# A change to a kernel

A Trainium2 kernel in Tile. Each change is traced through the code before it is run; then its result is given, and at the end why.

## The inputs

From the reference program:

~~~python
kernel_name = 'mk_adj_ffn_d2_adj_256_032f1b'
~~~

The reference program's inputs, by name, type and shape:

~~~text
x: float32 [128, 64, 256]
adj: int32 [128, 64, 64]
L0_gnn_W: float32 [256, 256]
L0_gnn_a: float32 [512, 1]
L0_ffn_router_w: float32 [8, 256]
L0_ffn_w1: float32 [8, 256, 256]
L0_ffn_b1: float32 [8, 256]
L0_ffn_w2: float32 [8, 256, 256]
L0_ffn_b2: float32 [8, 256]
L1_gnn_W: float32 [256, 256]
L1_gnn_a: float32 [512, 1]
L1_ffn_Wg: float32 [256, 8]
L1_ffn_bg: float32 [8]
L1_ffn_bias: float32 [8]
L1_ffn_W1: float32 [8, 256, 512]
L1_ffn_b1: float32 [8, 512]
L1_ffn_W2: float32 [8, 512, 256]
L1_ffn_b2: float32 [8, 256]
~~~

## The kernel

This version passes the check below. Lines that stand in the diff are not repeated here, as marked.

~~~python
from contextlib import ExitStack
import concourse.bass as bass
import concourse.tile as tile
from concourse import mybir
from concourse.masks import make_identity, make_upper_triangular
from concourse._compat import with_exitstack
F32 = mybir.dt.float32
I32 = mybir.dt.int32
AF = mybir.ActivationFunctionType
# ... lines 10 to 15 stand in the diff
KD = D // P
E = 8
TT = 4
TB = TT * P
NEG_BIG = 9000000000000000.0
LN_EPS = 1e-5
ALPHA = 0.2
SL = 256
ST = SL // P
ROW = D + 2
META = D
@with_exitstack
def adj_ffn_kernel(
    ctx: ExitStack,
    tc: tile.TileContext,
    x: bass.AP,
    adj: bass.AP,
    gnn_w: list,
    gnn_a: list,
    router: list,
    w1: list,
    b1: list,
    w2: list,
    b2: list,
    bg: bass.AP,
    gbias: bass.AP,
    out: bass.AP,
):
    nc = tc.nc
    N = x.shape[0]
    NT = N // P
    NB = N // TB
    CAP = N + SL
    SB = 2 * TB // SL
    LAG = 2
    SF = SB * LAG + E - 1
    KS = (2 * LAG + 2) * SB // 2
    HC = [w.shape[2] // P for w in w1]
    O2 = [KD * h * P for h in HC]
    OB2 = [o + h * D for o, h in zip(O2, HC)]
    OB1 = [o + D for o in OB2]
    WC = [o + h for o, h in zip(OB1, HC)]
    const = ctx.enter_context(tc.tile_pool(name="const", bufs=1))
    work = ctx.enter_context(tc.tile_pool(name="work", bufs=3))
    small = ctx.enter_context(tc.tile_pool(name="small", bufs=2))
    slot = ctx.enter_context(tc.tile_pool(name="slot", bufs=2))
    ps_c = ctx.enter_context(tc.tile_pool(name="ps_c", bufs=2, space=bass.MemoryType.PSUM))
    ps_s = ctx.enter_context(tc.tile_pool(name="ps_s", bufs=1, space=bass.MemoryType.PSUM))
    x_t = x.rearrange("(b t p) d -> b p t d", t=TT, p=P)
    adj_t = adj.rearrange("(b t p) j -> b p t j", t=TT, p=P)
    out_t = out.rearrange("(b t p) d -> b p t d", t=TT, p=P)
    def dram(name, shape):
        return nc.dram_tensor(name, shape, F32, kind="Internal").ap()
    lists = [dram(f"lists{l}", (E * CAP + E * SL, ROW)) for l in range(2)]
    res = [dram(f"res{l}", (2 * N, D)) for l in range(2)]
    xres = [dram(f"xres{l}", (N, D)) for l in range(2)]
    bcat = [dram(f"bcat{l}", (E, P, D + HC[l])) for l in range(2)]
    res_t = [r.rearrange("(b t p k) d -> b p t (k d)", t=TT, p=P, k=2) for r in res]
    xres_t = [r.rearrange("(b t p) d -> b p t d", t=TT, p=P) for r in xres]
    ident = const.tile([P, P], F32, name="ident")
    make_identity(nc, ident)
    imod = const.tile([P, NG], F32, name="imod")
    nc.gpsimd.tensor_tensor(imod, ident[:, 0:NG], ident[:, NG : 2 * NG], ALU.add)
    same = const.tile([P, P], F32, name="same")
    nc.gpsimd.memset(same, 0.0)
    for g in range(2):
        r = slice(g * NG, (g + 1) * NG)
        nc.gpsimd.memset(same[r, r], 1.0)
    before = const.tile([P, P], F32, name="before")
    make_upper_triangular(nc, before, 1.0, diag=False)
    ones = const.tile([P, P], F32, name="ones")
    nc.gpsimd.memset(ones, 1.0)
    nhalf = const.tile([P, TT], F32, name="nhalf")
    nc.gpsimd.memset(nhalf, -0.5)
    order = const.tile([P, E], F32, name="order")
    eidx = const.tile([P, E + 1], F32, name="eidx")
    start = const.tile([P, E], F32, name="start")
    upto = const.tile([P, E, E], F32, name="upto")
    nc.gpsimd.memset(upto, 0.0)
    for e in range(E):
        nc.gpsimd.memset(order[:, e : e + 1], float(E - e))
        nc.gpsimd.memset(eidx[:, e : e + 1], float(e))
        nc.gpsimd.memset(start[:, e : e + 1], float(e * CAP))
        nc.gpsimd.memset(upto[:, e, 0 : e + 1], 1.0)
    nc.gpsimd.memset(eidx[:, E : E + 1], float(E))
    def counted(name, shape, pattern, base, mult):
        ti = const.tile(shape, I32, name=f"{name}_i")
        nc.gpsimd.iota(ti, pattern=pattern, base=base, channel_multiplier=mult)
        t = const.tile(shape, F32, name=name)
        nc.vector.tensor_copy(t, ti)
        return t
    token2 = counted("token2", [P, NT], [[2 * P, NT]], 0, 2)
    steps = counted("steps", [P, KS], [[SL, KS]], 0, 0)
    snum = counted("snum", [P, SF], [[1, SF]], 0, 0)
    pad = const.tile([P, ST, ROW], F32, name="pad")
    nc.gpsimd.memset(pad, 0.0)
    nc.gpsimd.memset(pad[:, :, META : META + 1], float(2 * N))
    nc.gpsimd.memset(pad[:, :, META + 1 : META + 2], -1.0)
    pT_bd = [const.tile([P, TT, P], F32, name=f"pT_bd{i}") for i in range(3)]
    for t in pT_bd:
        nc.gpsimd.memset(t, 0.0)
    gw = []
    for l in range(2):
        gw.append(const.tile([P, KD, D + 2], F32, name=f"gw{l}"))
        av = const.tile([P, KD, 2], F32, name=f"av{l}")
        nc.sync.dma_start(
            out=gw[l][:, :, 0:D], in_=gnn_w[l].rearrange("(k p) f -> p k f", p=P)
        )
        nc.sync.dma_start(out=av, in_=gnn_a[l])
        wt = work.tile([P, KD, D], F32, tag="xt", name=f"wt{l}", bufs=2)
        for o in range(KD):
            pt = ps_c.tile([P, D], F32, tag="a", name=f"pwt{l}_{o}")
            for k in range(KD):
                nc.tensor.transpose(
                    pt[:, k * P : (k + 1) * P], gw[l][:, k, o * P : (o + 1) * P], ident
                )
            nc.vector.tensor_copy(wt[:, o, :], pt)
        for k in range(KD):
            pa = ps_c.tile([P, 2], F32, tag="a", name=f"pa{l}_{k}")
            for o in range(KD):
                nc.tensor.matmul(
                    pa,
                    lhsT=wt[:, o, k * P : (k + 1) * P],
                    rhs=av[:, o, :],
                    start=(o == 0),
                    stop=(o == KD - 1),
                )
            nc.vector.tensor_copy(gw[l][:, k, D : D + 2], pa)
    rw = []
    for l in range(2):
        t = const.tile([P, KD, E], F32, name=f"rw{l}")
        nc.sync.dma_start(out=t, in_=router[l].rearrange("(k p) e -> p k e", p=P))
        rw.append(t)
    gb2 = const.tile([P, 2, E], F32, name="gb2")
# ... lines 150 to 181 stand in the diff
            nc.scalar.activation(
                outs(t), xb[:, t, :], AF.Identity, bias=nb[:, t : t + 1], scale=rs[:, t : t + 1]
            )
    def transposed(src, tag, ptag, name):
        xt = work.tile([P, KD, TB], F32, tag=tag, name=f"xt_{name}", bufs=2)
        for k in range(KD):
            pt = ps_c.tile([P, TB], F32, tag=ptag, name=f"pt_{name}_{k}")
            for t in range(TT):
                nc.tensor.transpose(
                    pt[:, t * P : (t + 1) * P], src[:, t, k * P : (k + 1) * P], ident
                )
            if k % 2 == 0:
                nc.vector.tensor_copy(xt[:, k, :], pt)
# ... lines 195 to 206 stand in the diff
            for k in range(KD):
                nc.tensor.matmul(
                    pw,
                    lhsT=xt[:, k, t * P : (t + 1) * P],
                    rhs=gw[l][:, k, :],
                    start=(k == 0),
                    stop=(k == KD - 1),
                )
            nc.scalar.copy(wh[:, t, :], pw)
        sm2 = work.tile([P, TT, NG], F32, tag="sm2", name=f"sm2_{name}")
        nc.vector.tensor_tensor(
            sm2,
            imod.unsqueeze(1).to_broadcast([P, TT, NG]),
# ... lines 220 to 225 stand in the diff
            pe,
            lhsT=ident,
            rhs=wh[:, :, D : D + 1].to_broadcast([P, TT, NG]),
            start=False,
            stop=True,
        )
        ee = work.tile([P, TT, NG], F32, tag="ee", name=f"ee_{name}")
        if l == 1:
            nc.scalar.copy(ee, pe)
            nc.vector.scalar_tensor_tensor(ee, ee, ALPHA, ee, ALU.mult, ALU.max)
            nc.vector.tensor_tensor(ee, ee, m, ALU.add)
        else:
            nc.vector.tensor_tensor(ee, pe, m, ALU.add)
        mx = small.tile([P, TT], F32, tag="emx", name=f"emx_{name}")
        nc.vector.tensor_reduce(mx, ee, AX.X, ALU.max, negate=True)
        sm = small.tile([P, TT], F32, tag="esm", name=f"esm_{name}")
        for t in range(TT):
            nc.scalar.activation(
# ... lines 244 to 274 stand in the diff
        nc.vector.tensor_reduce(mx, lg, AX.X, ALU.max)
        eq = small.tile([P, TT, E], F32, tag="eq", name=f"eq_{name}")
        nc.vector.tensor_tensor(
            eq, lg, mx.unsqueeze(2).to_broadcast([P, TT, E]), ALU.is_equal
        )
        nc.vector.tensor_tensor(
            eq, eq, order.unsqueeze(1).to_broadcast([P, TT, E]), ALU.mult
        )
        mo = small.tile([P, TT], F32, tag="mo", name=f"mo_{name}", bufs=4)
        nc.vector.tensor_reduce(mo, eq, AX.X, ALU.max)
        oh = small.tile([P, TT, E], F32, tag="oh", name=f"oh_{name}", bufs=4)
        nc.vector.tensor_tensor(
            oh, eq, mo.unsqueeze(2).to_broadcast([P, TT, E]), ALU.is_equal
        )
        return mx, mo, oh
    cs = [const.tile([P, NT, 2], F32, name=f"cs{l}") for l in range(2)]
    base = [start, start]
    done = [None, None]
    written = [[], []]
    def unordered(group, ins, keep=()):
        tc.declare_no_dep(
# ... lines 296 to 306 stand in the diff
                nc.tensor.matmul(
                    pl[:, t, :],
                    lhsT=tT[:, k, t * P : (t + 1) * P],
                    rhs=rw[l][:, k, :],
                    start=(k == 0),
                    stop=(k == KD - 1),
                )
# ... lines 314 to 330 stand in the diff
        nc.tensor.matmul(pn[:, 1, :], lhsT=ones, rhs=mf, start=True, stop=True)
        at = small.tile([P, TT + 1, E], F32, tag="at", name=f"at_{name}", bufs=3)
        nc.vector.tensor_copy(at[:, 0, :], base[l])
        for t in range(TT):
            nc.vector.tensor_tensor(
                at[:, t + 1, :], at[:, t, :], pn[:, 1, t * E : (t + 1) * E], ALU.add
            )
        base[l] = at[:, TT, :]
        ps = small.tile([P, TT, E], F32, tag="ps", name=f"ps_{name}")
        nc.vector.tensor_tensor(
            ps, pn[:, 0, :].rearrange("p (t e) -> p t e", e=E), at[:, 0:TT, :], ALU.add
        )
        pos = small.tile([P, 2, TT], F32, tag="pos", name=f"pos_{name}")
        for k, oh in enumerate((oh1, oh2)):
            nc.vector.tensor_tensor(oh, oh, ps, ALU.mult)
# ... lines 346 to 356 stand in the diff
                ins = nc.gpsimd.indirect_dma_start(
                    out=lists[l],
                    out_offset=bass.IndirectOffsetOnAxis(ap=ix[:, k, t : t + 1], axis=0),
                    in_=tn[:, t, :],
                    in_offset=None,
                )
# ... lines 363 to 376 stand in the diff
        wr = []
        for e in range(E):
            r = nc.values_load(
                bi[0:1, e : e + 1], engines=[SP], min_val=0, max_val=E * CAP - SL,
                skip_runtime_bounds_check_because="a list ends within its room",
            )
            ins = nc.sync.dma_start(
                out=lists[l][bass.ds(r, SL), :].rearrange("(t p) d -> p t d", p=P), in_=pad
            )
            unordered(f"lists{l}", ins)
            wr.append(ins)
        written[l].append(wr)
    def plan(l, name, n, last):
        if done[l] is None:
            du = small.tile([P, E + 1], F32, tag="du", name=f"du_{name}", bufs=3)
            nc.vector.tensor_scalar(du, eidx, float(CAP // SL), None, ALU.mult)
            done[l] = du
        lf = small.tile([P, E], F32, tag="lf", name=f"lf_{name}")
        nc.vector.scalar_tensor_tensor(lf, done[l][:, 0:E], -float(SL), base[l], ALU.mult, ALU.add)
        gt = small.tile([P, E, KS], F32, tag="gt", name=f"gt_{name}")
        if not last:
            nc.vector.tensor_scalar(lf, lf, float(SL - 1), None, ALU.subtract)
        nc.vector.tensor_tensor(
            gt,
            lf.unsqueeze(2).to_broadcast([P, E, KS]),
            steps.unsqueeze(1).to_broadcast([P, E, KS]),
            ALU.is_gt,
        )
        ns = small.tile([P, E], F32, tag="ns", name=f"ns_{name}")
        nc.vector.tensor_reduce(ns, gt, AX.X, ALU.add)
        cu = small.tile([P, E, E], F32, tag="cu", name=f"cu_{name}")
        nc.vector.tensor_tensor(cu, upto, ns.unsqueeze(1).to_broadcast([P, E, E]), ALU.mult)
        cum = small.tile([P, E], F32, tag="cum", name=f"cum_{name}")
        nc.vector.tensor_reduce(cum, cu, AX.X, ALU.add)
        ge = small.tile([P, SF, E + 1], F32, tag="ge", name=f"ge_{name}")
        nc.vector.tensor_tensor(
            ge[:, 0:n, 0:E],
            cum.unsqueeze(1).to_broadcast([P, n, E]),
            snum[:, 0:n].unsqueeze(2).to_broadcast([P, n, E]),
            ALU.is_le,
        )
        es = small.tile([P, SF], F32, tag="es", name=f"es_{name}", bufs=5)
        nc.vector.tensor_reduce(es[:, 0:n], ge[:, 0:n, 0:E], AX.X, ALU.add)
        pv = small.tile([P, E + 1], F32, tag="pv", name=f"pv_{name}")
        nc.vector.tensor_tensor(pv[:, 0:E], cum, ns, ALU.subtract)
        nc.vector.tensor_scalar(pv[:, E : E + 1], eidx[:, 0:1], float(SB * LAG), None, ALU.add)
        w = small.tile([P, E + 1], F32, tag="w", name=f"w_{name}")
        nc.vector.tensor_tensor(w, done[l], pv, ALU.subtract)
        nc.vector.tensor_tensor(
            ge[:, 0:n, :],
            eidx.unsqueeze(1).to_broadcast([P, n, E + 1]),
            es[:, 0:n].unsqueeze(2).to_broadcast([P, n, E + 1]),
            ALU.is_equal,
        )
        nc.vector.tensor_tensor(
            ge[:, 0:n, :], ge[:, 0:n, :], w.unsqueeze(1).to_broadcast([P, n, E + 1]), ALU.mult
        )
        us = small.tile([P, SF], F32, tag="us", name=f"us_{name}")
        nc.vector.tensor_reduce(us[:, 0:n], ge[:, 0:n, :], AX.X, ALU.add)
        tab = small.tile([P, 2, SF], I32, tag="tab", name=f"tab_{name}", bufs=5)
        nc.vector.tensor_tensor(tab[:, 0, 0:n], us[:, 0:n], snum[:, 0:n], ALU.add)
        nc.vector.tensor_scalar(tab[:, 1, 0:n], es[:, 0:n], float(E - 1), None, ALU.min)
        if not last:
            tk = small.tile([P, E], F32, tag="tk", name=f"tk_{name}")
            nc.vector.tensor_scalar(tk, pv[:, 0:E], -1.0, float(n), ALU.mult, ALU.add)
            nc.vector.scalar_tensor_tensor(tk, tk, 0.0, ns, ALU.max, ALU.min)
            du = small.tile([P, E + 1], F32, tag="du", name=f"du2_{name}", bufs=3)
            nc.vector.tensor_copy(du[:, E : E + 1], done[l][:, E : E + 1])
            nc.vector.tensor_tensor(du[:, 0:E], done[l][:, 0:E], tk, ALU.add)
            done[l] = du
        return es, tab, sum(written[l], [])
    def fetch(l, name, s, tab, filled):
        u = nc.values_load(
            tab[0:1, 0, s : s + 1], engines=[SP], min_val=0, max_val=(E * CAP + E * SL) // SL - 1,
            skip_runtime_bounds_check_because="the plan's units are within the lists",
        )
        xg = slot.tile([P, ST, ROW], F32, tag="xg", name=f"xg_{name}", bufs=8)
        ins = nc.sync.dma_start(
            out=xg, in_=lists[l][bass.ds(u * SL, SL), :].rearrange("(t p) d -> p t d", p=P)
# ... lines 456 to 538 stand in the diff
        if l == 0:
            nc.sync.dma_start(out=xs, in_=x_t[b])
        else:
            nc.sync.dma_start(out=xs, in_=xres_t[l - 1][b])
            yb = work.tile([P, TT, 2 * D], F32, tag="yb", name=f"yb{l}_{b}", bufs=2)
            nc.sync.dma_start(out=yb, in_=res_t[l - 1][b])
        if l < 2:
            ai = work.tile([P, TT, NG], I32, tag="adj", name=f"adj{l}_{b}")
            nc.sync.dma_start(out=ai, in_=adj_t[b])
        return xs, yb, ai
    def combine(l, b, xs, yb):
        for t in range(TT):
            for k in range(2):
                nc.vector.scalar_tensor_tensor(
                    xs[:, t, :],
                    yb[:, t, k * D : (k + 1) * D],
                    cs[l - 1][:, b * TT + t, k : k + 1],
                    xs[:, t, :],
# ... lines 557 to 622 stand in the diff
    from concourse.bass_utils import run_bass_kernel_spmd as _run
    a = {n: _np.ascontiguousarray(v) for n, v in inputs.items()}
    def laid(v):
        return _np.ascontiguousarray(v)
    def scores(v):
        return laid(v.reshape(2, KD, P).transpose(2, 1, 0))
    def hidden(v):
        return laid(v.reshape(E, -1, P).transpose(2, 0, 1))
    nc = _bacc.Bacc("TRN2", target_bir_lowering=False, num_devices=1)
    arrays = {}
    def given(name, v):
        arrays[f"in_{name}_dram"] = v
        return nc.dram_tensor(
            f"in_{name}_dram", v.shape, mybir.dt.from_np(v.dtype), kind="ExternalInput"
        ).ap()
    n, g, d = a["x"].shape
    args = [
        given("x", a["x"].reshape(n * g, d)),
        given("adj", a["adj"].reshape(n * g, g)),
        [given(f"gnn_w{l}", a[f"L{l}_gnn_W"]) for l in range(2)],
        [given(f"gnn_a{l}", scores(a[f"L{l}_gnn_a"])) for l in range(2)],
        [given("router0", laid(a["L0_ffn_router_w"].T)), given("router1", a["L1_ffn_Wg"])],
        [given("w1_0", a["L0_ffn_w1"]), given("w1_1", a["L1_ffn_W1"])],
        [given("b1_0", hidden(a["L0_ffn_b1"])), given("b1_1", hidden(a["L1_ffn_b1"]))],
        [given("w2_0", a["L0_ffn_w2"]), given("w2_1", a["L1_ffn_W2"])],
        [given("b2_0", a["L0_ffn_b2"]), given("b2_1", a["L1_ffn_b2"])],
        given("bg", a["L1_ffn_bg"]),
        given("bias", a["L1_ffn_bias"]),
    ]
    out = nc.dram_tensor("out_dram", (n * g, d), F32, kind="ExternalOutput").ap()
    with tile.TileContext(nc) as tc:
        adj_ffn_kernel(tc, *args, out)
    r = _run(nc, [arrays], core_ids=[0])
    return r.results[0]["out_dram"].reshape(n, g, d)
~~~

## The check

Each version is built for the chip and then run in the instruction-level simulator with its race detector on. The run must end, and the outputs must be finite and agree with the reference within bounds. A version can fail by a data race, a semaphore race, a deadlock, NaN or inf, wrong values, a read of memory that it has not written, or a refusal by the build. The simulator fills memory that was never written with NaN and refuses most reads of bytes that still belong to an earlier tile. Tile gives a tile its slot at its first write; tiles of one tag take their slots in the order in which the code first writes them, while other ready work may be reordered; a deadlock over slots is found when the kernel is built.

## Change 1, to the kernel above

~~~diff
--- before.py
+++ after.py
@@ -10,6 +10,7 @@
 ALU = mybir.AluOpType
 AX = mybir.AxisListType
 SP = mybir.EngineType.SP
+ORDERED = {SP, mybir.EngineType.PE, mybir.EngineType.DVE, mybir.EngineType.Activation}
 P = 128
 NG = 64
 D = 256
@@ -150,32 +151,32 @@
     nc.sync.dma_start(out=gb2[:, 0, :], in_=bg.partition_broadcast(P))
     nc.sync.dma_start(out=gb2[:, 1, :], in_=gbias.partition_broadcast(P))
     def gather_biases(l):
-        q = nc.scalar
         tb = work.tile([P, E, D + HC[l]], F32, tag="b2", name=f"tb{l}", bufs=1)
-        q.dma_start(
+        nc.sync.dma_start(
             out=tb[:, :, 0:D],
             in_=b2[l].rearrange("e d -> (e d)").partition_broadcast(P).rearrange(
                 "p (e d) -> p e d", e=E
             ),
         )
-        q.dma_start(out=tb[:, :, D : D + HC[l]], in_=b1[l])
+        nc.sync.dma_start(out=tb[:, :, D : D + HC[l]], in_=b1[l])
         if l == 0:
             nc.vector.tensor_scalar(tb[:, :, 0:D], tb[:, :, 0:D], -2.0, None, ALU.add)
-        q.dma_start(out=bcat[l].rearrange("e p d -> p e d"), in_=tb)
-    def mask_of(ai, b):
-        m = work.tile([P, TT, NG], F32, tag="cap", name=f"cap_{b}")
-        nc.gpsimd.tensor_scalar(m, ai, 0.0, -NEG_BIG, ALU.is_le, ALU.mult)
-        return m
-    def layernorm(xb, outs, name):
+        return tb
+    def put_biases(l, tb):
+        nc.sync.dma_start(out=bcat[l].rearrange("e p d -> p e d"), in_=tb)
+    def ln_stats(xb, name):
         st = small.tile([P, TT, 6], F32, tag="st", name=f"st_{name}")
-        mv = small.tile([P, TT, 2], F32, tag="mv", name=f"mv_{name}")
+        mv = small.tile([P, TT, 2], F32, tag="mv", name=f"mv_{name}", bufs=4)
         for t in range(TT):
             nc.vector.bn_stats(st[:, t, :], xb[:, t, :])
             nc.vector.bn_aggr(mv[:, t, :], st[:, t, :])
         ve = small.tile([P, TT], F32, tag="ve", name=f"ve_{name}")
         nc.vector.tensor_scalar(ve, mv[:, :, 1], LN_EPS, None, ALU.add)
-        rs = small.tile([P, TT], F32, tag="rs", name=f"rs_{name}")
+        rs = small.tile([P, TT], F32, tag="rs", name=f"rs_{name}", bufs=4)
         nc.gpsimd.tensor_tensor(rs, ve, nhalf, ALU.pow)
+        return mv, rs
+    def ln_apply(xb, stats, outs, name):
+        mv, rs = stats
         nb = small.tile([P, TT], F32, tag="nb", name=f"nb_{name}")
         nc.vector.scalar_tensor_tensor(nb, mv[:, :, 0], -1.0, rs, ALU.mult, ALU.mult)
         for t in range(TT):
@@ -195,12 +196,20 @@
             else:
                 nc.scalar.copy(xt[:, k, :], pt)
         return xt
-    def attend(l, b, xb, xs, ai):
+    def attend(l, b, blk):
         name = f"g{l}_{b}"
-        m = mask_of(ai, b)
+        xs, yb, ai = blk["in"]
+        if l > 0:
+            combine(l, b, xs, yb)
+        stats = ln_stats(xs, name)
+        m = work.tile([P, TT, NG], F32, tag="cap", name=f"cap_{name}")
+        nc.gpsimd.tensor_scalar(m, ai, 0.0, -NEG_BIG, ALU.is_le, ALU.mult)
+        yield
         xn = work.tile([P, TT, D], F32, tag="xn", name=f"xn_{name}")
-        layernorm(xs, lambda t: xn[:, t, :], name)
+        ln_apply(xs, stats, lambda t: xn[:, t, :], name)
+        yield
         xt = transposed(xn, "xt", "a", name)
+        yield
         wh = work.tile([P, TT, D + 2], F32, tag="wh", name=f"wh_{name}")
         for t in range(TT):
             pw = ps_c.tile([P, D + 2], F32, tag="a", name=f"pw_{name}_{t}")
@@ -220,6 +229,7 @@
             wh[:, :, D + 1 : D + 2].to_broadcast([P, TT, NG]),
             ALU.mult,
         )
+        yield
         pe = ps_c.tile([P, TT, NG], F32, tag="a", name=f"pe_{name}")
         nc.tensor.matmul(pe, lhsT=same, rhs=sm2, start=True, stop=False)
         nc.tensor.matmul(
@@ -244,31 +254,39 @@
                 ee[:, t, :], ee[:, t, :], AF.Exp, bias=mx[:, t : t + 1],
                 accum_out=sm[:, t : t + 1],
             )
+        yield
         rc = small.tile([P, TT], F32, tag="erc", name=f"erc_{name}")
         nc.vector.reciprocal(rc, sm)
         nc.vector.tensor_tensor(ee, ee, rc.unsqueeze(2).to_broadcast([P, TT, NG]), ALU.mult)
+        yield
         pp = ps_c.tile([NG, TT, P], F32, tag="a", name=f"pp_{name}")
         for t in range(TT):
             nc.tensor.transpose(pp[:, t, :], ee[:, t, :], ident)
         pT = pT_bd[b % 3]
         nc.vector.tensor_copy(pT[0:NG, :, 0:NG], pp[:, :, 0:NG])
         nc.scalar.copy(pT[NG:P, :, NG:P], pp[:, :, NG:P])
+        yield
+        po, ex = [], []
         for h in range(TT // 2):
-            po = ps_c.tile([P, 2, D], F32, tag="a", name=f"po_{name}_{h}")
+            po.append(ps_c.tile([P, 2, D], F32, tag="a", name=f"po_{name}_{h}"))
             for j in range(2):
                 nc.tensor.matmul(
-                    po[:, j, :],
+                    po[h][:, j, :],
                     lhsT=pT[:, 2 * h + j, :],
                     rhs=wh[:, 2 * h + j, 0:D],
                     start=True,
                     stop=True,
                 )
+            ex.append(work.tile([P, 2, D], F32, tag="ex", name=f"ex_{name}_{h}"))
+            nc.scalar.activation(ex[h], po[h], AF.Exp)
+        yield
+        xb = work.tile([P, TT, D], F32, tag="xb", name=f"xb_{name}")
+        blk["xb"] = xb
+        for h in range(TT // 2):
             r = slice(2 * h, 2 * h + 2)
-            ex = work.tile([P, 2, D], F32, tag="ex", name=f"ex_{name}_{h}")
-            nc.scalar.activation(ex, po, AF.Exp)
-            nc.vector.scalar_tensor_tensor(xb[:, r, :], po, 0.0, xs[:, r, :], ALU.max, ALU.add)
+            nc.vector.scalar_tensor_tensor(xb[:, r, :], po[h], 0.0, xs[:, r, :], ALU.max, ALU.add)
             nc.vector.scalar_tensor_tensor(
-                xb[:, r, :], ex, 1.0, xb[:, r, :], ALU.min, ALU.add
+                xb[:, r, :], ex[h], 1.0, xb[:, r, :], ALU.min, ALU.add
             )
     def largest(lg, name):
         mx = small.tile([P, TT], F32, tag="mx", name=f"mx_{name}", bufs=4)
@@ -296,11 +314,19 @@
             ins.ins, group=group, keep=[i.ins for i in keep], reason="different rows"
         )
         tc.add_to_no_dep_group(group, ins.ins)
-    def route(l, b, xb):
+    def route(l, b, blk):
         name = f"r{l}_{b}"
+        xb = blk["xb"]
+        stats = ln_stats(xb, name)
+        yield
         tn = work.tile([P, TT, ROW], F32, tag="tn", name=f"tn_{name}")
-        layernorm(xb, lambda t: tn[:, t, 0:D], name)
+        ln_apply(xb, stats, lambda t: tn[:, t, 0:D], name)
+        yield
         tT = transposed(tn, "tT", "r", name)
+        if l == 0:
+            nc.gpsimd.tensor_tensor(xb, xb, tn[:, :, 0:D], ALU.add)
+        nc.gpsimd.dma_start(out=xres_t[l][b], in_=xb)
+        yield
         pl = ps_c.tile([P, TT, E], F32, tag="r", name=f"pl_{name}")
         for t in range(TT):
             for k in range(KD):
@@ -314,17 +340,32 @@
         lg = small.tile([P, TT, E], F32, tag="lg", name=f"lg_{name}")
         if l == 0:
             nc.vector.tensor_copy(lg, pl)
-            nc.gpsimd.tensor_tensor(xb, xb, tn[:, :, 0:D], ALU.add)
         else:
             nc.vector.tensor_tensor(lg, pl, gb2[:, 0:1, :].to_broadcast([P, TT, E]), ALU.add)
             nc.vector.tensor_tensor(lg, lg, gb2[:, 1:2, :].to_broadcast([P, TT, E]), ALU.add)
-        nc.gpsimd.dma_start(out=xres_t[l][b], in_=xb)
         m1, o1, oh1 = largest(lg, f"{name}a")
+        yield
         l2 = small.tile([P, TT, E], F32, tag="l2", name=f"l2_{name}")
         nc.vector.scalar_tensor_tensor(l2, oh1, -1e30, lg, ALU.mult, ALU.add)
         m2, o2, oh2 = largest(l2, f"{name}b")
         mm = small.tile([P, TT, E], F32, tag="mm", name=f"mm_{name}")
         nc.vector.tensor_tensor(mm, oh1, oh2, ALU.add)
+        q = small.tile([P, TT], F32, tag="q", name=f"q_{name}")
+        nc.vector.tensor_tensor(q, m2, m1, ALU.subtract)
+        yield
+        nc.scalar.activation(q, q, AF.Exp)
+        yield
+        r = slice(b * TT, (b + 1) * TT)
+        c1 = small.tile([P, TT], F32, tag="c1", name=f"c1_{name}")
+        nc.vector.tensor_scalar(c1, q, 1.0, None, ALU.add)
+        nc.vector.reciprocal(c1, c1)
+        nc.vector.tensor_copy(cs[l][:, r, 0:1], c1.unsqueeze(2))
+        nc.vector.tensor_tensor(cs[l][:, r, 1:2], q.unsqueeze(2), c1.unsqueeze(2), ALU.mult)
+        nc.vector.tensor_copy(tn[:, :, META : META + 1], token2[:, r].unsqueeze(2))
+        nc.vector.tensor_scalar(
+            tn[:, :, META + 1 : META + 2], o1.unsqueeze(2), -1.0, float(E), ALU.mult, ALU.add
+        )
+        yield
         pn = ps_c.tile([P, 2, TT * E], F32, tag="r", name=f"pn_{name}")
         mf = mm.rearrange("p t e -> p (t e)")
         nc.tensor.matmul(pn[:, 0, :], lhsT=before, rhs=mf, start=True, stop=True)
@@ -346,11 +387,7 @@
             nc.vector.tensor_reduce(pos[:, k, :], oh, AX.X, ALU.add)
         ix = small.tile([P, 2, TT], I32, tag="ix", name=f"ix_{name}")
         nc.vector.tensor_copy(ix, pos)
-        r = slice(b * TT, (b + 1) * TT)
-        nc.vector.tensor_copy(tn[:, :, META : META + 1], token2[:, r].unsqueeze(2))
-        nc.vector.tensor_scalar(
-            tn[:, :, META + 1 : META + 2], o1.unsqueeze(2), -1.0, float(E), ALU.mult, ALU.add
-        )
+        yield
         wr = []
         for t in range(TT):
             for k in range(2):
@@ -363,14 +400,9 @@
                 unordered(f"lists{l}", ins)
                 wr.append(ins)
         written[l].append(wr)
-        q = small.tile([P, TT], F32, tag="q", name=f"q_{name}")
-        nc.vector.tensor_tensor(q, m2, m1, ALU.subtract)
-        nc.scalar.activation(q, q, AF.Exp)
-        c1 = small.tile([P, TT], F32, tag="c1", name=f"c1_{name}")
-        nc.vector.tensor_scalar(c1, q, 1.0, None, ALU.add)
-        nc.vector.reciprocal(c1, c1)
-        nc.vector.tensor_copy(cs[l][:, r, 0:1], c1.unsqueeze(2))
-        nc.vector.tensor_tensor(cs[l][:, r, 1:2], q.unsqueeze(2), c1.unsqueeze(2), ALU.mult)
+        yield
+        if b >= LAG:
+            blk["plan"] = plan(l, f"p{l}_{b}", SB, False)
     def fill_up(l):
         bi = small.tile([P, E], I32, tag="bi", name=f"bi{l}")
         nc.vector.tensor_copy(bi, base[l])
@@ -456,83 +488,123 @@
         )
         unordered(f"lists{l}", ins, keep=filled)
         return xg
-    def run_slot(l, name, s, es, tab, xg):
-        func = AF.Gelu if l == 0 else AF.Relu
-        e = nc.values_load(
-            tab[0:1, 1, s : s + 1], engines=[SP], min_val=0, max_val=E - 1,
-            skip_runtime_bounds_check_because="the plan's experts are below E",
-        )
-        wc = slot.tile([P, WC[l]], F32, tag="wc", name=f"wc_{name}", bufs=3)
-        nc.sync.dma_start(
-            out=wc[:, 0 : O2[l]].rearrange("p (k f) -> p k f", k=KD),
-            in_=w1[l][bass.ds(e, 1), :, :].rearrange("o (k p) f -> p (o k) f", p=P),
-        )
-        nc.sync.dma_start(
-            out=wc[:, O2[l] : OB2[l]].rearrange("p (k f) -> p k f", k=HC[l]),
-            in_=w2[l][bass.ds(e, 1), :, :].rearrange("o (k p) f -> p (o k) f", p=P),
-        )
-        nc.sync.dma_start(
-            out=wc[:, OB2[l] : WC[l]],
-            in_=bcat[l][bass.ds(e, 1), :, :].rearrange("o p f -> (o p) f"),
-        )
-        to = slot.tile([P, ST], I32, tag="to", name=f"to_{name}", bufs=6)
-        nc.vector.scalar_tensor_tensor(
-            to,
-            xg[:, :, META + 1],
-            es[:, s : s + 1],
-            xg[:, :, META],
-            ALU.not_equal,
-            ALU.add,
-        )
-        px = ps_s.tile([P, KD, SL], F32, tag="px", name=f"px_{name}")
-        for k in range(KD):
+    class Slots:
+        def __init__(self, l):
+            self.l, self.all = l, []
+            self.nw = self.nx = self.nh = self.ny = 0
+        def fetch(self, name, n, es, tab, filled):
+            for s in range(n):
+                k = len(self.all)
+                xg = fetch(self.l, f"s{self.l}_{k}", s, tab, filled)
+                self.all.append({"s": s, "es": es, "tab": tab, "xg": xg})
+        def weights(self):
+            l, k = self.l, self.nw
+            if k == len(self.all):
+                return
+            self.nw += 1
+            sl = self.all[k]
+            e = nc.values_load(
+                sl["tab"][0:1, 1, sl["s"] : sl["s"] + 1], engines=[SP], min_val=0, max_val=E - 1,
+                skip_runtime_bounds_check_because="the plan's experts are below E",
+            )
+            wc = slot.tile([P, WC[l]], F32, tag="wc", name=f"wc_s{l}_{k}", bufs=3)
+            nc.sync.dma_start(
+                out=wc[:, 0 : O2[l]].rearrange("p (k f) -> p k f", k=KD),
+                in_=w1[l][bass.ds(e, 1), :, :].rearrange("o (k p) f -> p (o k) f", p=P),
+            )
+            nc.sync.dma_start(
+                out=wc[:, O2[l] : OB2[l]].rearrange("p (k f) -> p k f", k=HC[l]),
+                in_=w2[l][bass.ds(e, 1), :, :].rearrange("o (k p) f -> p (o k) f", p=P),
+            )
+            nc.sync.dma_start(
+                out=wc[:, OB2[l] : WC[l]],
+                in_=bcat[l][bass.ds(e, 1), :, :].rearrange("o p f -> (o p) f"),
+            )
+            sl["wc"] = wc
+        def x(self):
+            l, k = self.l, self.nx
+            if k == len(self.all) or k > self.nh:
+                return
+            self.nx += 1
+            sl = self.all[k]
+            while self.nw < min(k + 2, len(self.all)):
+                self.weights()
+            xg = sl["xg"]
+            px = ps_s.tile([P, KD, SL], F32, tag="px", name=f"px_s{l}_{k}")
+            for c in range(KD):
+                for t in range(ST):
+                    nc.tensor.transpose(
+                        px[:, c, t * P : (t + 1) * P], xg[:, t, c * P : (c + 1) * P], ident
+                    )
+            xT = slot.tile([P, KD, SL], F32, tag="xT", name=f"xT_s{l}_{k}")
+            nc.vector.tensor_copy(xT, px)
+            to = slot.tile([P, ST], I32, tag="to", name=f"to_s{l}_{k}", bufs=6)
+            nc.vector.scalar_tensor_tensor(
+                to,
+                xg[:, :, META + 1],
+                sl["es"][:, sl["s"] : sl["s"] + 1],
+                xg[:, :, META],
+                ALU.not_equal,
+                ALU.add,
+            )
+            sl["xT"], sl["to"] = xT, to
+        def h(self):
+            l, k = self.l, self.nh
+            if k == self.nx:
+                return
+            self.nh += 1
+            sl = self.all[k]
+            wc, xT = sl["wc"], sl["xT"]
+            hT = slot.tile([P, HC[l], SL], F32, tag="hT", name=f"hT_s{l}_{k}")
+            for f in range(0, HC[l], 2):
+                ph = ps_s.tile([P, 2, SL], F32, tag="ph", name=f"ph_s{l}_{k}_{f}", bufs=2)
+                for j in range(2):
+                    for c in range(KD):
+                        o = c * HC[l] * P + (f + j) * P
+                        nc.tensor.matmul(
+                            ph[:, j, :],
+                            lhsT=wc[:, o : o + P],
+                            rhs=xT[:, c, :],
+                            start=(c == 0),
+                            stop=(c == KD - 1),
+                        )
+                    nc.scalar.activation(
+                        hT[:, f + j, :], ph[:, j, :], AF.Gelu if l == 0 else AF.Relu,
+                        bias=wc[:, OB1[l] + f + j : OB1[l] + f + j + 1],
+                    )
+            sl["hT"] = hT
+            self.weights()
+        def y(self):
+            l, k = self.l, self.ny
+            if k == self.nh:
+                return
+            self.ny += 1
+            sl = self.all[k]
+            wc, hT, to = sl["wc"], sl["hT"], sl["to"]
+            py = ps_s.tile([P, ST, D], F32, tag="py", name=f"py_s{l}_{k}")
             for t in range(ST):
-                nc.tensor.transpose(
-                    px[:, k, t * P : (t + 1) * P], xg[:, t, k * P : (k + 1) * P], ident
-                )
-        xT = slot.tile([P, KD, SL], F32, tag="xT", name=f"xT_{name}")
-        nc.vector.tensor_copy(xT, px)
-        hT = slot.tile([P, HC[l], SL], F32, tag="hT", name=f"hT_{name}")
-        for f in range(0, HC[l], 2):
-            ph = ps_s.tile([P, 2, SL], F32, tag="ph", name=f"ph_{name}_{f}", bufs=2)
-            for j in range(2):
-                for k in range(KD):
-                    o = k * HC[l] * P + (f + j) * P
+                for f in range(HC[l]):
                     nc.tensor.matmul(
-                        ph[:, j, :],
-                        lhsT=wc[:, o : o + P],
-                        rhs=xT[:, k, :],
-                        start=(k == 0),
-                        stop=(k == KD - 1),
+                        py[:, t, :],
+                        lhsT=hT[:, f, t * P : (t + 1) * P],
+                        rhs=wc[:, O2[l] + f * D : O2[l] + (f + 1) * D],
+                        start=(f == 0),
+                        stop=(f == HC[l] - 1),
                     )
-                nc.scalar.activation(
-                    hT[:, f + j, :], ph[:, j, :], func,
-                    bias=wc[:, OB1[l] + f + j : OB1[l] + f + j + 1],
-                )
-        py = ps_s.tile([P, ST, D], F32, tag="py", name=f"py_{name}")
-        for t in range(ST):
-            for f in range(HC[l]):
-                nc.tensor.matmul(
-                    py[:, t, :],
-                    lhsT=hT[:, f, t * P : (t + 1) * P],
-                    rhs=wc[:, O2[l] + f * D : O2[l] + (f + 1) * D],
-                    start=(f == 0),
-                    stop=(f == HC[l] - 1),
-                )
-        ys = slot.tile([P, ST, D], F32, tag="ys", name=f"ys_{name}", bufs=4)
-        nc.vector.tensor_tensor(
-            ys, py, wc[:, OB2[l] : OB1[l]].unsqueeze(1).to_broadcast([P, ST, D]), ALU.add
-        )
-        for t in range(ST):
-            ins = nc.gpsimd.indirect_dma_start(
-                out=res[l],
-                out_offset=bass.IndirectOffsetOnAxis(ap=to[:, t : t + 1], axis=0),
-                in_=ys[:, t, :],
-                in_offset=None,
-                bounds_check=2 * N - 1,
-                oob_is_err=False,
-            )
-            unordered(f"res{l}", ins)
+            ys = slot.tile([P, ST, D], F32, tag="ys", name=f"ys_s{l}_{k}", bufs=4)
+            nc.vector.tensor_tensor(
+                ys, py, wc[:, OB2[l] : OB1[l]].unsqueeze(1).to_broadcast([P, ST, D]), ALU.add
+            )
+            for t in range(ST):
+                ins = nc.gpsimd.indirect_dma_start(
+                    out=res[l],
+                    out_offset=bass.IndirectOffsetOnAxis(ap=to[:, t : t + 1], axis=0),
+                    in_=ys[:, t, :],
+                    in_offset=None,
+                    bounds_check=2 * N - 1,
+                    oob_is_err=False,
+                )
+                unordered(f"res{l}", ins)
     def load_block(l, b):
         xs = work.tile([P, TT, D], F32, tag="xs", name=f"xs{l}_{b}")
         ai = yb = None
@@ -557,66 +629,95 @@
                     ALU.mult,
                     ALU.add,
                 )
-    def routed(l, b, xs, yb, ai):
-        if l > 0:
-            combine(l, b, xs, yb)
-        xb = work.tile([P, TT, D], F32, tag="xb", name=f"xb{l}_{b}")
-        attend(l, b, xb, xs, ai)
-        route(l, b, xb)
-    def fetched(l, b, n, p):
-        es, tab, filled = p
-        xg = [fetch(l, f"s{l}_{b}_{s}", s, tab, filled) for s in range(n)]
-        return b, es, tab, xg
-    def slots(l, now, then):
-        b, es, tab, xg = now
-        for s, rows in enumerate(xg):
-            if s == SB // 2 and then:
-                then = fetched(*then)
-            run_slot(l, f"s{l}_{b}_{s}", s, es, tab, rows)
-        return then
     def rest_of_lists(l):
         for e in range(E):
             r = E * CAP + e * SL
             nc.sync.dma_start(
                 out=lists[l][r : r + SL, :].rearrange("(t p) d -> p t d", p=P), in_=pad
             )
-    ctx.enter_context(tc.manual_schedule(engines={SP}))
-    AHEAD = 2
+    tb0 = gather_biases(0)
+    ctx.enter_context(tc.manual_schedule(engines=ORDERED))
     for l in range(2):
-        loaded = [load_block(l, b) for b in range(AHEAD)]
-        plans, now = {}, None
-        for b in range(NB):
-            routed(l, b, *loaded.pop(0))
-            if b + AHEAD < NB:
-                loaded.append(load_block(l, b + AHEAD))
-            if l == 0 and b == 0:
-                gather_biases(0)
-            if l == 0 and b == LAG + 1:
-                gather_biases(1)
+        slots = Slots(l)
+        blks = [{} for _ in range(NB)]
+        def load(b):
+            if b < NB:
+                blks[b]["in"] = load_block(l, b)
+                blks[b]["a"] = attend(l, b, blks[b])
+        def a(b, n=1):
+            if b < NB:
+                for _ in range(n):
+                    next(blks[b]["a"], None)
+        def r(b, n=1):
+            if 0 <= b < NB:
+                if "r" not in blks[b]:
+                    blks[b]["r"] = route(l, b, blks[b])
+                for _ in range(n):
+                    next(blks[b]["r"], None)
+        load(0)
+        load(1)
+        if l == 0:
+            put_biases(0, tb0)
+        a(0, 2)
+        for t in range(-1, NB):
+            n = t + 1
+            load(t + 2) if t >= 0 else None
+            if l == 0 and t == 1:
+                put_biases(1, gather_biases(1))
                 rest_of_lists(0)
+            if l == 0 and t == 2:
                 rest_of_lists(1)
-            if b >= LAG:
-                plans[b] = plan(l, f"p{l}_{b}", SB, False)
-            if b == LAG + 1:
-                now = fetched(l, LAG, SB, plans[LAG])
-            if b >= LAG + 2:
-                now = slots(l, now, (l, b - 1, SB, plans[b - 1]))
-        now = slots(l, now, (l, NB - 1, SB, plans[NB - 1]))
-        slots(l, now, None)
+            a(n)
+            slots.h()
+            a(n)
+            slots.x()
+            r(t)
+            slots.y()
+            a(n)
+            r(t)
+            slots.h()
+            a(n)
+            slots.x()
+            r(t)
+            slots.y()
+            a(n)
+            slots.h()
+            a(n)
+            r(t)
+            slots.x()
+            a(n)
+            slots.y()
+            if t - 1 >= LAG:
+                slots.fetch(f"s{l}_{t - 1}", SB, *blks[t - 1]["plan"])
+            r(t)
+            r(n)
+            r(t)
+            a(t + 2)
+            slots.h()
+            r(n)
+            slots.x()
+            r(t)
+            a(t + 2)
+            slots.y()
+            r(t)
+        slots.fetch(f"s{l}_{NB - 1}", SB, *blks[NB - 1]["plan"])
         fill_up(l)
-        es, tab, filled = plan(l, f"p{l}_{NB}", SF, True)
-        xg = [fetch(l, f"s{l}_{NB}_{s}", s, tab, filled) for s in range(SB)]
-        for s in range(SF):
-            run_slot(l, f"s{l}_{NB}_{s}", s, es, tab, xg[s])
-            if s + SB < SF:
-                xg.append(fetch(l, f"s{l}_{NB}_{s + SB}", s + SB, tab, filled))
-    loaded = [load_block(2, b) for b in range(AHEAD)]
+        rest = plan(l, f"p{l}_{NB}", SF, True)
+        left = SF
+        while slots.ny < len(slots.all):
+            slots.h()
+            slots.x()
+            slots.y()
+            if left and len(slots.all) - slots.nx < SB:
+                slots.fetch(f"s{l}_{NB}", SF, *rest)
+                left = 0
+    loaded = [load_block(2, b) for b in range(2)]
     for b in range(NB):
         xs, yb, _ = loaded.pop(0)
         combine(2, b, xs, yb)
         nc.scalar.dma_start(out=out_t[b], in_=xs)
-        if b + AHEAD < NB:
-            loaded.append(load_block(2, b + AHEAD))
+        if b + 2 < NB:
+            loaded.append(load_block(2, b + 2))
 def kernel(**inputs):
     import numpy as _np
     import concourse.bacc as _bacc
~~~

### Trace

1. Hunks in order.
 - `ORDERED` holds SP, PE, DVE and Activation.
 - `gather_biases` returns `tb` (tag `b2`, bufs=1); `put_biases` writes `bcat`.
 - `layernorm` is split into `ln_stats` and `ln_apply`; `mv` and `rs` get bufs=4.
 - `attend` becomes a generator with stages around PSUM tag `a`; `po` and `ex` become lists of two.
 - `route` becomes a generator: the `xres` store, `q`, `c1`, `cs` and the META writes move, and `plan` becomes its last stage.
 - `run_slot` becomes class `Slots` with counters `nw`, `nx`, `nh`, `ny` over tags `xg` (8), `wc` (3), `xT` (2), `to` (6), `hT` (2), `px`, `ph`, `py`, `ys`.
 - The driver interleaves generators and slots under `tc.manual_schedule(engines=ORDERED)`; the tail fetches `SF` rows in one call.

2. Constants: P=128, TB=512, SL=256, ST=2, SB = 2*512/256 = 4, LAG=2, SF = 4*2+8-1 = 15.

3. Biases. `tb0` is written before the manual schedule and read by `put_biases(0, tb0)` on SP after `load(1)`. `gather_biases(1)` reuses the only `b2` slot at t=1, after that read in SP order. Layer 0's first bias read comes with `weights()` at t=3. Closed.

4. Do the stages of `attend` line up? There are nine: stats, apply, transpose, wh, pe/exp, reciprocal, pp, po, xb. Two `a(t + 2)` calls run in the earlier iteration (`a(0, 2)` for block 0), then seven `a(n)` calls follow. 2+7 = 9, so `blk["xb"]` exists before the first `r(n)`. The two `po` tiles fill both slots of tag `a`; the next call for that block reads them, and the `slots` and `r` calls between take no slot of tag `a`. Closed.

5. `route` has ten stages: stats, apply, transpose, pl, l2, exp, c1/META, pn, scatter, plan. Two `r(n)` calls plus eight `r(t)` calls make ten, so `blk["plan"]` is set by the end of iteration t and read at t+1, or after the loop for NB-1. The META writes of stage 7 precede the scatter of stage 9. `xb` is changed on gpsimd after the transposes read `tn`, and `tn` itself is only read there. Closed.

6. Main-loop slots. At t=3 the first fetch makes entries 0..3; the later `slots.x()` does x(0), loading weights 0 and 1. At t=4: h(0), x(1), y(0), h(1), x(2), y(1), h(2), x(3), y(2); then entries 4..7 are fetched with no entry left before x; then h(3), x(4), y(3). Eight `xg` slots suffice in this middle trip. On the last trip three entries remain before x, and the fetch for NB-1 adds four, giving seven. Its newest fetch reuses a slot whose x is already earlier in the code. Closed.

7. How far does `nw` run ahead? x(0) brings `nw` to 2. h(0) calls `self.weights()`, giving 3. x(1) requires 3 and adds nothing; h(1) gives 4; x(2) requires 4. After x(X-1), with `nx` = X, `nw` is X+1: the weights issued reach index X.

8. The tail. It starts with seven entries not yet through x. Each trip does h, x, y, taking that number to 6, 5, 4, 3. When `if left and len(slots.all) - slots.nx < SB:` sees 3, it runs `slots.fetch(f"s{l}_{NB}", SF, *rest)`, whose loop `for s in range(n):` issues fifteen `xg` loads one after another with no x between them. Does that outrun the eight slots of `bufs=8`?

9. Let `nx` = X there, so entries up to X+2 exist and the new loads have indices X+3+i for i=0..14. Load X+3+i takes the slot of entry X-5+i.
 - i=0..4: entries X-5..X-1, whose transposes and `to` read stand earlier in the code. These pass.
 - i=5: needs x(X), which stands later in the code.
 - i=14: needs x(X+9), also later.
A later reader on another engine is not itself a cycle, since PE and DVE may run on while SP waits. The test is whether those readers need anything behind the blocked load on SP.

10. x(k) cannot stand before h(k-1), by `k > self.nh`, and PE is in `ORDERED`, so its instructions keep code order. h(k-1) reads `wc` of entry k-1, loaded by `nc.sync.dma_start` on SP.
 - i=5: x(X) follows h(X-1); wc X-1 was issued. It passes.
 - i=6: x(X+1) follows h(X); wc X was issued, the last one by step 7. It passes.
 - i=7: the load of `xg` X+10 needs the slot of X+2, hence x(X+2), hence h(X+1), hence `wc` X+1. That load is issued by the `self.weights()` of h(X-1), on the trip after the whole fetch call, so it stands behind load i=7 on SP.
SP is in `ORDERED` too. Load i=7 waits for x(X+2) on PE; PE waits at h(X+1) for wc X+1; wc X+1 waits behind load i=7. The cycle closes.

11. Could `wc` be further ahead, or PE slip past? `wc` has bufs=3 and `weights()` runs only from h and x, so no more are issued. Even if the transposes slipped past the matmuls, `xT` has two slots and its reuse needs h to read the older one. i=14 would need x(X+9), with weights only to X. No order escapes it. The removed code issued four loads and then one per `run_slot`, with that slot's weights in between; the new call drops this interleaving.

12. Does it depend on data or on NB? The tail starts with seven for any NB that reaches this steady pattern, `SF` is the constant 15, and the slots are static. Layer 0 already meets it.

13. Remaining places. Operands keep their engines: `pow` stays on gpsimd over SBUF tiles, and gpsimd gets no PSUM operand. The added buffers of `mv` and `rs` are a few dozen bytes per partition. The banks are unchanged: two tags of two in `ps_c`, plus px, two ph and py. `sl["wc"]` is set before h reads it, by the while loop in `x`.

14. Weighing: steps 3 to 6 and 13 show no fault. Steps 8 to 12 show a wait cycle among the SP loads of `xg`, the PE work and the SP loads of `wc`, certain on every schedule. Slot cycles are found when the kernel is built, so it is met before any value is computed. The forecast is a deadlock at the tail fetch of layer 0.

Verdict before the run: it deadlocks (chance of passing: 4 in 100).

### Result

The version deadlocked.

~~~text
DeadlockException: Deadlock detected!
Tile xg_s0_63_6492 (needed by I-6493, InstDMACopy from kernel.py::486) is waiting for a slot of tag 'xg' of pool 'slot' (bufs=8); all of that tag's slots are held by xg_s0_55_6244, xg_s0_56_6457, xg_s0_57_6462, xg_s0_58_6467, xg_s0_59_6472, xg_s0_60_6477, xg_s0_61_6482, xg_s0_62_6487.
If the tiles on a line above must be live at the same time, raise bufs= for their tag or give some of them another tag.
  line 754, in kernel: with tile.TileContext(nc) as tc:
~~~

## Trying a fix

Step 10 found it. With X=53, `xg_s0_63` is its load i=7, waiting for the slot of `xg_s0_55`, entry X+2; `xg_s0_56` to `xg_s0_62` are i=0..6. A repair must put the `x`, `h` and weight loads between the tail's fetches.

~~~diff
--- before.py
+++ after.py
@@ -493,6 +493,6 @@
             self.l, self.all = l, []
             self.nw = self.nx = self.nh = self.ny = 0
-        def fetch(self, name, n, es, tab, filled):
-            for s in range(n):
+        def fetch(self, name, n, es, tab, filled, first=0):
+            for s in range(first, n):
                 k = len(self.all)
                 xg = fetch(self.l, f"s{self.l}_{k}", s, tab, filled)
@@ -704,12 +704,12 @@
         fill_up(l)
         rest = plan(l, f"p{l}_{NB}", SF, True)
-        left = SF
+        left = 0
         while slots.ny < len(slots.all):
             slots.h()
             slots.x()
             slots.y()
-            if left and len(slots.all) - slots.nx < SB:
-                slots.fetch(f"s{l}_{NB}", SF, *rest)
-                left = 0
+            while left < SF and len(slots.all) - slots.nx < SB:
+                slots.fetch(f"s{l}_{NB}", left + 1, *rest, first=left)
+                left += 1
     loaded = [load_block(2, b) for b in range(2)]
     for b in range(NB):
~~~

Each new load now has index at most `nx` + 3, so its slot belongs to entry `nx` - 5 or older, whose readers stand earlier. `wc` k+1 reuses the slot of k-2, after `y(k-2)`. All fifteen rows are still fetched once, and no space is added. The remaining risk is a fault in layer 1 or a race that the build's stop hid; the traced stages give none, so a pass is likely. Chance of passing: 86 in 100.

The patched version passed the check.

The pass confirms that the deadlock is gone and that no race, NaN or wrong value was hidden behind it in the simulator; the patched version was not run on a chip. The patch cures the fault. It gives up the single call for all fifteen loads and keeps the staged driver. "A repair must put" is too strong: sixteen `xg` slots would also end this wait if space allowed. Fifteen would not: the last load, `xg_s0_70`, would then take the slot of `xg_s0_55`, entry X+2, and close the same cycle. The four-load calls need no mending.

## Why change 1 failed

On an in-order queue, a load that waits for a slot must not stand ahead of a load that the slot's reader needs. Here `ORDERED` fixes the order on SP and PE, and `k > self.nh` puts `x` behind `h`; the message names the `xg` slots only, and the `wc` link follows from the code. Before the change, the tail issued four loads and then one after each `run_slot`, whose weights stood in between.

On a chip. The build stops while the instructions are being ordered, so no program exists and nothing reaches a chip.

The trace in hindsight. Steps 8 to 10 decided it.

Step 7 generalises wrongly: "After x(X-1), with `nx` = X, `nw` is X+1". At the end of a batch the early return in `weights()` and `min(k + 2, len(self.all))` cap it: after x(3) with four entries, `nw` is 4, not 5. At X = 53 the formula gives 54, which holds, so the finding stands.

The message agrees with NB: 56 entries before the tail fetch means 4*(NB-2) = 56, so NB is 16, and layer 0 fails. The pass of the patched version bears out that the stages of the main loop, in both layers, hide no second deadlock.

To carry over. When loads of a `bufs`-limited tag are batched into one call on an in-order queue, check for each load whose slot is still held by an entry not yet read whether the reader that frees it, or work that its engine must do first, needs another load queued behind the batch. Count the entries that already wait before the batch: here the eighth load of the call was stuck with eight slots.
